# A change to a kernel

A Trainium2 kernel in Tile for eight cores. Each change is traced through the code before it is run; then its result is given, and at the end why.

## The inputs

From the reference program:

~~~python
kernel_name = 'mk_vit_tower_cls_d1_tok_img1024_r4_543267'
~~~

The reference program's inputs, by name, type and shape, before any split over the cores:

~~~text
x: bfloat16 [32, 3, 96, 96]
cls_tok: bfloat16 [1, 1, 256]
L0_tok_cls_token: bfloat16 [1, 1, 256]
L0_tok_cls_pos_embedding: bfloat16 [1, 1, 256]
L0_tok_ln1_g: bfloat16 [768]
L0_tok_ln1_b: bfloat16 [768]
L0_tok_W: bfloat16 [768, 256]
L0_tok_bias: bfloat16 [256]
L0_tok_ln2_g: bfloat16 [256]
L0_tok_ln2_b: bfloat16 [256]
L0_attn_W: bfloat16 [768, 256]
L0_attn_b: bfloat16 [768]
L0_ffn_centroids: bfloat16 [8, 256]
L0_ffn_ln_g: bfloat16 [8, 256]
L0_ffn_ln_b: bfloat16 [8, 256]
L0_ffn_w1: bfloat16 [8, 1024, 256]
L0_ffn_b1: bfloat16 [8, 1024]
L0_ffn_w2: bfloat16 [8, 256, 1024]
L0_ffn_b2: bfloat16 [8, 256]
~~~

## The kernel

This version passes the check below.

~~~python
import numpy as np
import ml_dtypes
from concourse import mybir
import concourse.bass as bass
BF = mybir.dt.bfloat16
F32 = mybir.dt.float32
FR = mybir.dt.float32r
F16 = mybir.dt.float16
OP = mybir.AluOpType
ACTF = mybir.ActivationFunctionType
AX = mybir.AxisListType
G8 = [list(range(8))]
CORES = ("core_a", "core_b", "hbm")
EPS = 1e-5
CAP = 48
NB = CAP // 16
T = 38
def input_shard_spec():
    return {
        "x": (CORES, None, None, None),
        "L0_ffn_ln_g": (CORES, None),
        "L0_ffn_ln_b": (CORES, None),
        "L0_ffn_w1": (CORES, None, None),
        "L0_ffn_b1": (CORES, None),
        "L0_ffn_w2": (CORES, None, None),
    }
def _consts():
    pos = np.arange(36)
    hy, wx = pos // 6, pos % 6
    omega = (1.0 / np.float32(10000.0) ** (np.arange(64, dtype=np.float32) / np.float32(63))).astype(np.float32)
    xx = wx[:, None].astype(np.float32) * omega[None]
    yy = hy[:, None].astype(np.float32) * omega[None]
    pe36 = np.concatenate([np.sin(xx), np.cos(xx), np.sin(yy), np.cos(yy)], 1)
    pe = np.zeros((128, 256), np.float32)
    t_of = np.arange(128) % 64
    i_of = np.arange(128) // 64
    valid = t_of < T
    for i in range(2):
        pe[64 * i + 2:64 * i + 38] = pe36
    nd = np.zeros((2, 128), np.float32)
    for b in range(2):
        nd[b] = valid & ((t_of >= 2) | ((b == 0) & (i_of == 0)))
    dup = lambda b, p: t_of[p] < 2 and not (b == 0 and i_of[p] == 0)
    L = np.zeros((3, 128, 128), np.float32)
    for li, (bs, bd) in enumerate(((0, 0), (0, 1), (1, 1))):
        for p in range(128):
            if not valid[p]:
                continue
            if dup(bd, p):
                if t_of[p] == 1 and bs == 0:
                    L[li, 0, p] = 1.0
                continue
            for q in range(128):
                if nd[bs, q] and (bs < bd or q < p):
                    L[li, q, p] = 1.0
    mask = np.zeros((128, T), np.float32)
    maskt = np.zeros((128, T), np.float32)
    delta = np.zeros((128, T), np.float32)
    s_of = np.arange(T)
    for p in range(128):
        t = t_of[p]
        if t < T:
            mask[p] = np.where(s_of > t, -1e30, 0.0)
            maskt[p] = np.where(t > s_of, -1e30, 0.0)
            delta[p, t] = 1.0
    bones = (i_of[:, None] == i_of[None, :]).astype(np.float32)
    ind = np.zeros((128, 384), np.float32)
    patch = (t_of >= 2) & valid
    ind[0, 128:256] = patch
    ind[1, 256:384] = patch
    ind[2, 256:384] = t_of == 0
    ind[3, 256:384] = t_of == 1
    ind[4, 256:384] = t_of == 1
    pe_hi = pe.astype(ml_dtypes.bfloat16).astype(np.float32)
    pe_lo = pe - pe_hi
    row0 = np.zeros((128, 256), np.float32)
    row0[0, 0:128] = 1.0
    row0[0, 128:256] = ~valid
    e256 = np.tile(256.0 * np.arange(8), (128, 1))
    cb = np.concatenate([ind, pe_hi, pe_lo, row0, mask, maskt, delta, bones, L[0], L[1], L[2], nd[0][:, None], nd[1][:, None], e256], 1)
    kmask = np.zeros((128, 4), np.float32)
    for p in range(128):
        kmask[p, (p % 64) // 16] = 1.0
    cf = np.concatenate([kmask, (nd.T - 1.0) * 1e4, np.tile(np.arange(8.0), (128, 1)), np.eye(128)], 1)
    io = np.tile((256 * np.arange(8)[:, None] + np.arange(CAP)[None]).reshape(-1), (128, 1))
    return cb.astype(ml_dtypes.bfloat16), cf.astype(np.float32), io.astype(np.float16)
def kernel(tc, ins, outs):
    nc = tc.nc
    ET = mybir.EngineType
    with tc.sbuf_pool(name="sb", bufs=1) as pool, tc.psum_pool(name="ps", bufs=8) as pp:
        with tc.manual_schedule(engines={ET.PE, ET.DVE, ET.Activation}):
            _body(tc, nc, ins, outs, pool, pp)
def _body(tc, nc, ins, outs, pool, pp):
    ins = {k: v[(slice(None),) * len(v.shape)] for k, v in ins.items()}
    out = outs[0][:, :, :]
    cb_np, cf_np, io_np = _consts()
    cb_d = nc.inline_tensor(cb_np, name="cbf")
    cf_d = nc.inline_tensor(cf_np, name="cf32")
    io_d = nc.inline_tensor(io_np, name="cio")
    V, S, P, PE, Y = nc.vector, nc.scalar, nc.gpsimd, nc.tensor, nc.sync
    R2 = range(2)
    def sb(shape, dt, name):
        return pool.tile(shape, dt, name=name)
    def ps1(shape, dt, name):
        return pp.tile(shape, dt, name=name, tag="g")
    xt = sb([72, 16, 96], BF, "xt")
    xw = sb([72, 6, 16, 16], BF, "xw")
    idb = sb([128, 128], BF, "idb")
    W = sb([128, 2, 3, 256], BF, "W")
    NCB = cb_np.shape[1]
    cb = sb([128, NCB], BF, "cb")
    cf = sb([128, cf_np.shape[1]], F32, "cf")
    io = sb([128, 8 * CAP], F16, "io")
    wq = sb([128, 6, 256], BF, "wq")
    w1 = sb([128, 8, 256], BF, "w1")
    w2 = sb([128, 2, 1024], BF, "w2")
    gb1 = sb([128, 2, 2, 3], BF, "gb1")
    vec = sb([5, 256], BF, "vec")
    b2t = sb([8, 256], BF, "b2t")
    tbias = sb([1, 256], BF, "tbias")
    rows = sb([128, 768], BF, "rows")
    cen = sb([8, 256], BF, "cen")
    fgb = sb([128, 2, 2], BF, "fgb")
    fb1 = sb([128, 8], BF, "fb1")
    zb = sb([128, 512], BF, "zb")
    onesr = sb([128, 128], FR, "onesr")
    xT = sb([128, 6, 4, 64], FR, "xT")
    xsq = sb([128, 6, 4, 64], FR, "xsq")
    gW = sb([128, 6, 258], FR, "gW")
    V.memset(zb[:], 0.0)
    P.memset(idb[:], 0.0)
    P.affine_select(out=idb[:], in_=idb[:], compare_op=OP.not_equal, fill=1.0, base=0, pattern=[[-1, 128]], channel_multiplier=1)
    V.memset(rows[:], 0.0)
    Y.dma_start(out=xt[:], in_=ins["x"].rearrange("b c (h p) w -> (b c h) p w", p=16))
    S.dma_start(out=gb1[:, 0], in_=ins["L0_tok_ln1_g"].rearrange("(a q c) -> q a c", a=2, c=3))
    Y.dma_start(out=W[:], in_=ins["L0_tok_W"].rearrange("(a q c) d -> q a c d", a=2, c=3))
    S.dma_start(out=gb1[:, 1], in_=ins["L0_tok_ln1_b"].rearrange("(a q c) -> q a c", a=2, c=3))
    S.dma_start(out=tbias[:], in_=ins["L0_tok_bias"].unsqueeze(0))
    S.preload_act_table_set("natural_log_exp_and_others")
    Y.dma_start(out=cb[:], in_=cb_d[:, :])
    for j, (nm_, ap) in enumerate((("L0_tok_ln2_g", None), ("L0_tok_ln2_b", None), ("cls_tok", 0), ("L0_tok_cls_token", 0), ("L0_tok_cls_pos_embedding", 0))):
        P.dma_start(out=vec[j:j + 1], in_=ins[nm_].unsqueeze(0) if ap is None else ins[nm_][0])
    Y.dma_start(out=wq[:], in_=ins["L0_attn_W"].rearrange("(n p) c -> p n c", p=128))
    Y.dma_start(out=rows[0:1, 0:768], in_=ins["L0_attn_b"].unsqueeze(0))
    Y.dma_start(out=cf[:], in_=cf_d[:, :])
    Y.dma_start(out=fgb[:, 0, :], in_=ins["L0_ffn_ln_g"][0].rearrange("(n p) -> p n", p=128))
    Y.dma_start(out=fgb[:, 1, :], in_=ins["L0_ffn_ln_b"][0].rearrange("(n p) -> p n", p=128))
    Y.dma_start(out=w1[:], in_=ins["L0_ffn_w1"][0].rearrange("(n p) d -> p n d", p=128))
    Y.dma_start(out=cen[:], in_=ins["L0_ffn_centroids"])
    Y.dma_start(out=w2[:], in_=ins["L0_ffn_w2"][0].rearrange("(n p) f -> p n f", p=128))
    Y.dma_start(out=io[:], in_=io_d[:, :])
    Y.dma_start(out=fb1[:], in_=ins["L0_ffn_b1"][0].rearrange("(n p) -> p n", p=128))
    Y.dma_start(out=b2t[:], in_=ins["L0_ffn_b2"])
    o = 0
    def cut(n):
        nonlocal o
        o += n
        return cb[:, o - n:o]
    ind = cut(384)[0:5]
    peh, pel = cut(256), cut(256)
    e0 = cut(128)
    inv0 = cut(128)
    mask, maskt, delta = cut(T), cut(T), cut(T)
    bones = cut(128)
    Lm = [cut(128) for _ in range(3)]
    ndc = [cut(1), cut(1)]
    e256 = cut(8)
    kmask = cf[:, 0:4]
    ndb = cf[:, 4:6]
    e8 = cf[:, 6:14]
    idf = cf[:, 14:142]
    xTp = xT[:].rearrange("p c b t -> p (c b) t")
    xsp = xsq[:].rearrange("p c b t -> p (c b) t")
    V.memset(xTp[:, :, 0:2].bitcast(F32), 0.0)
    V.memset(xTp[:, :, 38:64].bitcast(F32), 0.0)
    V.memset(xsp[:, :, 0:2].bitcast(F32), 0.0)
    V.memset(xsp[:, :, 38:64].bitcast(F32), 0.0)
    V.memset(onesr[:].bitcast(F32), 1.0)
    V.memset(gW[:, :, 256:258].bitcast(F32), 1.0)
    epst = sb([128, 2], F32, "epst")
    onesb = sb([1, 128], BF, "onesb")
    V.memset(onesb[:], 1.0)
    V.memset(epst[:, 0:1], EPS)
    V.memset(epst[:, 1:2], EPS * EPS)
    Vt = [sb([128, 16, 17], BF, f"Vt{b}") for b in R2]
    pat = sb([128, 16, 17], BF, "pat")
    P.memset(pat[:], 0.0)
    P.memset(pat[0:1, :, 16:17], 1.0)
    for b in R2:
        P.memset(Vt[b][:, :, 16:17], 1.0)
    wi = [0]
    def warm(n, on=None, w=128):
        src = zb[:, 0:w] if on is None else on
        d = ps1([128, src.shape[1]], F32, f"warm{wi[0]}")
        wi[0] += 1
        for _ in range(n):
            PE.matmul(d[:], lhsT=zb[:, 0:128], rhs=src, start=True, stop=True)
    def bits(t):
        return t[:].bitcast(BF).rearrange("p (n two) -> p n two", two=2)[:, :, 1]
    warm(26)
    xps = [ps1([128, 3, 4, 36], F32, f"xps{a}") for a in range(2)]
    xtv = xt[:].rearrange("q p (w z) -> q w p z", w=6)
    V.tensor_copy(xw[:, 0:3], xtv[:, 0:3])
    V.tensor_copy(xw[:, 3:6], xtv[:, 3:6])
    g1f = sb([128, 6], F32, "g1f")
    S.copy(g1f[:], gb1[:, 0].rearrange("p a c -> p (a c)"))
    Wv = W[:].rearrange("p a c d -> p (a c) d")
    b1f = gb1[:, 1].rearrange("p a c -> p (a c)")
    for a in range(2):
        for w in range(6):
            PE.matmul(xps[a][:, :, :, w::6].rearrange("p c b h -> p b c h"), lhsT=xw[:, w, a * 8:a * 8 + 8].rearrange("q p z -> q (p z)"),
                      rhs=idb[0:72, 0:72], start=True, stop=True)
        if a == 0:
            warm(2)
    ccp = ps1([128, 256], F32, "ccp")
    def pe_cc(ks):
        for k in ks:
            PE.matmul(ccp[:], lhsT=b1f[:, k:k + 1].broadcast_to([128, 128]), rhs=Wv[:, k], start=(k == 0), stop=False)
    pe_cc((0, 1))
    def gwv(k):
        V.tensor_scalar(gW[:, k, 0:256], Wv[:, k], g1f[:, k:k + 1], None, OP.mult)
    def gws(k):
        S.activation(gW[:, k, 0:256], Wv[:, k], ACTF.Copy, scale=g1f[:, k:k + 1])
    def xte(k):
        V.tensor_copy(xT[:, 3 * k:3 * k + 3, :, 2:38], xps[k][:])
    def xse(k):
        S.activation(xsq[:, 3 * k:3 * k + 3, :, 2:38], xps[k][:], ACTF.Square)
    P.tensor_scalar(gW[:, 2, 0:256], Wv[:, 2], g1f[:, 2:3], None, OP.mult)
    gwv(0), gwv(1), xte(0), xte(1)
    gws(3), gws(4), gws(5)
    cbs = sb([128, 256], F32, "cbs")
    xse(0)
    xse(1)
    def rsq(dst, var, eps=None, scale=1.0, bias=0.0):
        S.activation(dst, var, ACTF.Ln, bias=epst[:, 0:1] if eps is None else eps, scale=scale)
        S.activation(dst, dst, ACTF.Exp, scale=-0.5, bias=bias)
    def each(shape, dt, name):
        return [sb(shape, dt, f"{name}{b}") for b in R2]
    F = [128, 256]
    C1 = [128, 1]
    nm, msq, var, r1, r2, ra = (each(C1, F32, n) for n in ("nm", "msq", "var", "r1", "r2", "ra"))
    epm = each(C1, F32, "epm")
    u, z, wg, h, att, h1 = (each(F, F32, n) for n in ("u", "z", "wg", "h", "att", "hh"))
    st = [[sb([128, 6], F32, f"st{s}{b}") for b in R2] for s in range(3)]
    mv = [[sb([128, 2], F32, f"mv{s}{b}") for b in R2] for s in range(2)]
    xs0 = each(F, BF, "xs0")
    xsT = each([128, 2, 128], BF, "xsT")
    q = each([128, 2, 128], BF, "q")
    k_ = each([128, 2, 128], BF, "k")
    km = each([128, 4, 2, 128], BF, "km")
    WT = sb([128, 2, 768], BF, "WT")
    wps = {}
    def pe_wt(c):
        wps[c] = ps1([128, 768], BF, f"wps{c}")
        for n in range(6):
            PE.transpose(wps[c][:, n * 128:(n + 1) * 128], wq[:, n, c * 128:(c + 1) * 128], idb[:])
    yps, xp, qp, kp, vp = {}, {}, {}, {}, {}
    qps = {}
    def xTb(t, k, b):
        return t[:, k, 2 * b:2 * b + 2].rearrange("p i t -> p (i t)")
    def pe_y(b):
        yps[b] = ps1([128, 258], F32, f"yps{b}")
        for k in range(6):
            PE.matmul(yps[b][:], lhsT=xTb(xT, k, b), rhs=gW[:, k], start=(k == 0), stop=(k == 5))
    def pe_q(b):
        qps[b] = ps1([128, 128], F32, f"qps{b}")
        for k in range(6):
            PE.matmul(qps[b][:], lhsT=xTb(xsq, k, b), rhs=onesr[:], start=(k == 0), stop=(k == 5))
    csp = ps1([128, 256], F32, "csp")
    csb = sb([128, 256], F32, "csb")
    for j, k in enumerate((0, 3, 1, 4, 2, 5)):
        PE.matmul(csp[:], lhsT=onesr[:], rhs=gW[:, k, 0:256], start=(j == 0), stop=(j == 5))
    S.activation(csb[:], csp[:], ACTF.Copy, scale=-1.0 / 768)
    pe_y(0)
    pe_q(0)
    pe_cc((2, 3, 4, 5))
    PE.matmul(ccp[:], lhsT=onesb[:], rhs=tbias[:], start=False, stop=True)
    gbp = ps1([128, 2, 256], F32, "gbp")
    PE.matmul(gbp[:, 0], lhsT=ind[:, 128:256], rhs=vec[:], start=True, stop=True)
    PE.matmul(gbp[:, 1], lhsT=ind[:, 256:384], rhs=vec[:], start=True, stop=False)
    PE.matmul(gbp[:, 1], lhsT=idb[:], rhs=peh, start=False, stop=False)
    PE.matmul(gbp[:, 1], lhsT=idb[:], rhs=pel, start=False, stop=True)
    pe_y(1)
    pe_q(1)
    mrp = ps1([1, 128], F32, "mrp")
    for k in range(6):
        PE.matmul(mrp[:], lhsT=onesr[:, 0:1], rhs=xTb(xT, k, 1), start=(k == 0), stop=(k == 5))
    csr = sb([1, 256], FR, "csr")
    mrs = sb([1, 128], FR, "mrs")
    pe_wt(0)
    drep = sb([128, T, 8], BF, "drep")
    P.tensor_copy(drep[:], delta.unsqueeze(2).broadcast_to([128, T, 8]))
    fgf = sb([128, 2], F32, "fgf")
    P.tensor_copy(fgf[:], fgb[:, 0])
    fb1f = sb([128, 8], F32, "fb1f")
    cenm = sb([8, 1], F32, "cenm")
    cens = sb([8, 256], F32, "cens")
    cenc = sb([8, 256], F32, "cenc")
    w1u = sb([128, 2, 1024], BF, "w1u")
    w1T = sb([128, 2, 1024], BF, "w1T")
    w2T = sb([128, 8, 256], BF, "w2T")
    wp1, wp2 = {}, {}
    def pe_w1(c):
        wp1[c] = ps1([128, 1024], BF, f"w1p{c}")
        for n in range(8):
            PE.transpose(wp1[c][:, n * 128:(n + 1) * 128], w1[:, n, c * 128:(c + 1) * 128], idb[:])
    def pe_w2(hh):
        wp2[hh] = ps1([128, 4, 256], BF, f"w2p{hh}")
        for n in range(4):
            for c in range(2):
                PE.transpose(wp2[hh][:, n, c * 128:(c + 1) * 128], w2[:, c, (hh * 4 + n) * 128:(hh * 4 + n + 1) * 128], idb[:])
    def s_msq(b):
        S.activation(msq[b][:], yps[b][:, 256:257], ACTF.Square, scale=1.0 / 768)
    def v_nm(b):
        V.tensor_copy(nm[b][:], yps[b][:, 256:257])
    def v_var(b):
        V.tensor_scalar(epm[b][:], msq[b][:], -1.0, EPS, OP.mult, OP.add)
        V.scalar_tensor_tensor(var[b][:], qps[b][:, 0:1], 1.0 / 768, msq[b][:], OP.mult, OP.max)
    def v_u(b):
        V.scalar_tensor_tensor(u[b][:], csb[:], nm[b][:], yps[b][:, 0:256], OP.mult, OP.add)
    def r_ln1(b):
        rsq(r1[b][:], var[b][:], eps=epm[b][:])
    def v_z(b):
        V.scalar_tensor_tensor(z[b][:], u[0][:] if b == 0 else yps[1][:, 0:256], r1[b][:], cbs[:], OP.mult, OP.add)
    def v_bs(s, b, t):
        V.bn_stats(st[s][b][:], t)
    def v_ba(s, b):
        V.bn_aggr(mv[s][b][:], st[s][b][:])
    def v_w(b):
        V.scalar_tensor_tensor(wg[b][:], z[b][:], mv[0][b][:, 0:1], GB[:, 0], OP.subtract, OP.mult)
    def v_h(b):
        V.scalar_tensor_tensor(h[b][:], wg[b][:], r2[b][:], GB[:, 1], OP.mult, OP.add)
    def v_xs0(b):
        V.tensor_scalar(xs0[b][:], h[b][:], mv[1][b][:, 0:1], ra[b][:], OP.subtract, OP.mult)
    def pe_xp(b):
        xp[b] = ps1([128, 2, 128], BF, f"xp{b}")
        for c in range(2):
            PE.transpose(xp[b][:, c], xs0[b][:, c * 128:(c + 1) * 128], idb[:])
    def ev_w1(eng, c, lo, hi):
        (V.tensor_copy if eng is V else S.copy)(w1u[:, c, lo:hi], wp1[c][:, lo:hi])
    def sc_w1(c):
        P.tensor_scalar(w1T[:, c], w1u[:, c], fgf[:, c:c + 1], None, OP.mult)
    GB = sb([128, 2, 256], F32, "GB")
    s_msq(0)
    v_nm(0)
    v_var(0)
    r_ln1(0)
    S.copy(cbs[:], ccp[:])
    v_u(0)
    S.copy(GB[:], gbp[:])
    S.activation(csr[:], csp[0:1, :], ACTF.Copy, scale=-1.0 / 768)
    v_z(0)
    v_bs(0, 0, z[0][:])
    s_msq(1)
    S.copy(mrs[:], mrp[:])
    PE.matmul(yps[1][:, 0:256], lhsT=mrs[:], rhs=csr[:], start=False, stop=True, skip_group_check=True)
    pe_wt(1)
    pe_w1(0)
    pe_w1(1)
    v_ba(0, 0)
    rsq(r2[0][:], mv[0][0][:, 1:2])
    v_w(0)
    warm(2, bits(wg[0]))
    v_var(1)
    r_ln1(1)
    v_h(0)
    S.copy(WT[:, 0], wps[0][:])
    S.copy(WT[:, 1], wps[1][:])
    v_z(1)
    warm(2, bits(z[1]))
    v_bs(1, 0, h[0][:])
    warm(2, bits(h[0]))
    v_bs(0, 1, z[1][:])
    v_ba(1, 0)
    rsq(ra[0][:], mv[1][0][:, 1:2])
    v_ba(0, 1)
    rsq(r2[1][:], mv[0][1][:, 1:2])
    v_w(1)
    warm(2, bits(wg[1]))
    v_xs0(0)
    pe_xp(0)
    v_h(1)
    S.copy(xsT[0][:], xp[0][:])
    v_bs(1, 1, h[1][:])
    v_ba(1, 1)
    rsq(ra[1][:], mv[1][1][:, 1:2])
    v_xs0(1)
    def pe_qk(b):
        kp[b] = ps1([128, 2, 128], F32, f"kp{b}")
        qp[b] = ps1([128, 2, 128], F32, f"qp{b}")
        for n in (2, 3, 0, 1):
            dst = (qp if n < 2 else kp)[b][:, n % 2]
            PE.matmul(dst, lhsT=rows[:, n * 128:(n + 1) * 128], rhs=e0, start=True, stop=False)
            for c in range(2):
                PE.matmul(dst, lhsT=WT[:, c, n * 128:(n + 1) * 128], rhs=xsT[b][:, c], start=False, stop=(c == 1))
    def pe_v(b):
        vp[b] = ps1([128, 256], F32, f"vp{b}")
        PE.matmul(vp[b][:], lhsT=e0, rhs=rows[:, 512:768], start=True, stop=False)
        for c in range(2):
            PE.matmul(vp[b][:], lhsT=xsT[b][:, c], rhs=WT[:, c, 512:768], start=False, stop=(c == 1))
    def s_Vt(b):
        S.copy(Vt[b][:, :, 0:16], vp[b][:].rearrange("p (h d) -> p h d", d=16))
    def v_km(b, v):
        V.tensor_scalar(km[b][:, v], k_[b][:], kmask[:, v:v + 1], None, OP.mult)
    def s_km(b):
        S.activation(km[b][:, 0], k_[b][:], ACTF.Copy, scale=kmask[:, 0:1])
    mrep = mask.unsqueeze(1).broadcast_to([128, 8, T])
    mtrep = maskt.unsqueeze(1).broadcast_to([128, 8, T])
    sps, stp, negm, Dm, PT = {}, {}, {}, {}, {}
    def pe_M(tab, b, r):
        t = tab[b, r] = ps1([128, 304], F32, f"{'s' if tab is sps else 't'}ps{b}{r}")
        PE.matmul(t[:], lhsT=idb[:], rhs=mrep if tab is sps else mtrep, start=True, stop=False, skip_group_check=True)
    def pe_S(b, r):
        rs = slice(64 * r, 64 * r + 64)
        t = sps[b, r]
        for hf in range(2):
            for i in range(2):
                os_ = slice(64 * i, 64 * i + 64)
                PE.matmul(t[os_, hf * 152:hf * 152 + 152], lhsT=q[b][rs, hf, os_], rhs=km[b][rs, :, hf, 64 * i:64 * i + T],
                          start=False, stop=(hf == 1), skip_group_check=True)
    def v_max(b, r):
        negm[b, r] = sb([128, 8], BF, f"negm{b}{r}")
        V.tensor_reduce(negm[b, r][:], sps[b, r][:].rearrange("p (a s) -> p a s", s=T), AX.X, OP.max, negate=True)
    def v_D(b, r):
        Dm[b, r] = sb([128, T, 8], BF, f"D{b}{r}")
        V.tensor_tensor(Dm[b, r][:], drep[:], negm[b, r][:].unsqueeze(1).broadcast_to([128, T, 8]), OP.mult)
    def pe_ST(b, r):
        rs = slice(64 * r, 64 * r + 64)
        t = stp[b, r]
        for hf in range(2):
            for i in range(2):
                os_ = slice(64 * i, 64 * i + 64)
                for v in range(4):
                    PE.matmul(t[os_, hf * 152 + v * T:hf * 152 + (v + 1) * T], lhsT=km[b][rs, v, hf, os_], rhs=q[b][rs, hf, 64 * i:64 * i + T],
                              start=False, stop=False, skip_group_check=True)
    def pe_D(b, r):
        t = stp[b, r]
        PE.matmul(t[:], lhsT=bones, rhs=Dm[b, r][:].rearrange("p t a -> p a t"), start=False, stop=True, skip_group_check=True)
    def s_exp(b, r):
        t = stp[b, r]
        PT[b, r] = sb([128, 8, T], BF, f"PT{b}{r}")
        S.activation(PT[b, r][:].rearrange("p a t -> p (a t)"), t[:], ACTF.Exp, scale=0.25)
    ops = {}
    def pe_AV(b, rr=(0, 1)):
        if -1 in rr:
            ops[b] = ps1([128, 272], F32, f"op{b}")
            PE.matmul(ops[b][:], lhsT=inv0, rhs=pat[:].rearrange("p h d -> p (h d)"), start=True, stop=False, skip_group_check=True)
        op = ops[b]
        for r in rr:
            for i in range(2 if r >= 0 else 0):
                ks = slice(64 * i, 64 * i + T)
                for rem in range(8):
                    hf, v = divmod(rem, 4)
                    hd = hf * 8 + r * 4 + v
                    PE.matmul(op[ks, hd * 17:hd * 17 + 17], lhsT=PT[b, r][ks, rem], rhs=Vt[b][ks, hd], start=False, stop=True, skip_group_check=True)
    rc = each([128, 16], F32, "rc")
    def v_att(b, j):
        oi = ops[b][:].rearrange("p (h d) -> p h d", d=17)
        if j == 0:
            V.reciprocal(rc[b][:], oi[:, :, 16])
        elif j == 1:
            V.tensor_tensor(att[b][:].rearrange("p (h d) -> p h d", d=16), oi[:, :, 0:16], rc[b][:].unsqueeze(2).broadcast_to([128, 16, 16]), OP.mult)
        else:
            (P if b == 0 else V).tensor_tensor(h1[b][:], h[b][:], att[b][:], OP.add)
    cT = sb([128, 2, 8], F32, "cT")
    def pe_cent():
        for c in range(2):
            PE.transpose(cTp[:, c], cenc[:, c * 128:(c + 1) * 128], idf[0:8, 0:8])
    pe_qk(0)
    S.copy(k_[0][:], kp[0][:])
    S.copy(q[0][:], qp[0][:])
    pe_M(sps, 0, 0), pe_M(sps, 0, 1)
    pe_xp(1)
    for v in (1, 2):
        v_km(0, v)
    V.tensor_copy(xsT[1][:], xp[1][:])
    v_km(0, 3)
    s_km(0)
    pe_v(0)
    s_Vt(0)
    pe_M(sps, 1, 0), pe_M(sps, 1, 1)
    pe_S(0, 0)
    pe_S(0, 1)
    ev_w1(S, 0, 0, 1024)
    sc_w1(0)
    v_max(0, 0)
    v_max(0, 1)
    pe_qk(1)
    S.copy(k_[1][:], kp[1][:])
    S.copy(q[1][:], qp[1][:])
    s_km(1)
    for v in (1, 2, 3):
        v_km(1, v)
    v_D(0, 0)
    v_D(0, 1)
    pe_M(stp, 0, 0), pe_M(stp, 0, 1)
    pe_ST(0, 0)
    pe_ST(0, 1)
    pe_v(1)
    s_Vt(1)
    S.activation(cens[:], cen[:], ACTF.Copy, scale=-1.0 / 256, accum_out=cenm[:])
    P.tensor_scalar(cenc[:], cen[:], cenm[:], None, OP.add)
    pe_S(1, 0)
    pe_S(1, 1)
    pe_D(0, 0)
    s_exp(0, 0)
    pe_D(0, 1)
    s_exp(0, 1)
    v_max(1, 0)
    v_max(1, 1)
    v_D(1, 0)
    v_D(1, 1)
    pe_M(stp, 1, 0), pe_M(stp, 1, 1)
    pe_ST(1, 0)
    pe_ST(1, 1)
    pe_AV(0, (-1,))
    pe_D(1, 0)
    s_exp(1, 0)
    pe_D(1, 1)
    s_exp(1, 1)
    pe_AV(0, (0, 1))
    v_att(0, 0)
    v_att(0, 1)
    pe_AV(1, (-1, 0))
    pe_AV(1, (1,))
    v_att(0, 2)
    v_att(1, 0)
    v_att(1, 1)
    cTp = ps1([128, 2, 8], F32, "cTp")
    pe_cent()
    V.tensor_copy(cT[:], cTp[:])
    S.activation(w1T[:, 1], wp1[1][:], ACTF.Copy, scale=fgf[:, 1:2])
    ev_w1(S, 1, 0, 1024)
    warm(3, w=512)
    mx8 = sb([128, 2, 8], F32, "mx8")
    mx = mx8[:, :, 0]
    ix8 = sb([128, 2, 8], mybir.dt.uint32, "ix8")
    lv = sb([128, 2, 2], F32, "lv")
    s2 = sb([128, 2], F32, "s2")
    slot = sb([128, 2], F32, "slot")
    hT = each([128, 2, 128], F32, "hT")
    ge = each([128, 8], F32, "ge")
    t1 = each([128, 8], F32, "tt")
    m2 = each(C1, F32, "mm")
    ns2 = each(C1, F32, "ns2")
    oh = each([128, 8], BF, "oh")
    Pm = each([128, 8 * CAP], BF, "Pm")
    xn = each(F, BF, "xn")
    base = each(F, F32, "base")
    hp, rawp, posp = {}, {}, {}
    def pe_hT(b):
        hp[b] = ps1([128, 2, 128], F32, f"hp{b}")
        for c in range(2):
            PE.transpose(hp[b][:, c], h1[b][:, c * 128:(c + 1) * 128], idf)
        S.copy(hT[b][:], hp[b][:])
    def pe_raw(b):
        rawp[b] = ps1([128, 8], F32, f"rawp{b}")
        for c in range(2):
            PE.matmul(rawp[b][:], lhsT=hT[b][:, c], rhs=cT[:, c], start=(c == 0), stop=(c == 1))
    def v_bn3(b):
        V.bn_stats(st[2][b][:], h1[b][:])
    def v_lv(b):
        V.bn_aggr(lv[:, b], st[2][b][:])
    def v_oh(b, j):
        if j == 0:
            V.max(mx8[:, b], rawp[b][:])
        elif j == 1:
            V.max_index(ix8[:, b], mx8[:, b], rawp[b][:])
        else:
            V.tensor_tensor(oh[b][:], e8, ix8[:, b, 0:1].broadcast_to([128, 8]), OP.is_equal)
    def pe_pos(b):
        posp[b] = ps1([128, 8], F32, f"posp{b}")
        PE.matmul(posp[b][:], lhsT=idb[:], rhs=e256, start=True, stop=False)
        if b == 1:
            PE.matmul(posp[b][:], lhsT=Lm[1], rhs=oh[0][:], start=False, stop=False)
        PE.matmul(posp[b][:], lhsT=Lm[2 * b], rhs=oh[b][:], start=False, stop=True)
    def v_slot(b, j):
        if j == 0:
            V.tensor_tensor_reduce(out=t1[b][:], in0=oh[b][:], in1=posp[b][:], scale=1.0, scalar=0.0, op0=OP.mult, op1=OP.add, accum_out=slot[:, b:b + 1])
        else:
            V.tensor_scalar(Pm[b][:], io[:], slot[:, b:b + 1], None, OP.is_equal)
    def pe_b1():
        b1p = ps1([128, 8], F32, "b1p")
        for f in range(8):
            for c in range(2):
                PE.matmul(b1p[:, f:f + 1], lhsT=w1u[:, c, f * 128:(f + 1) * 128], rhs=fgb[:, 1, c:c + 1], start=(c == 0), stop=(c == 1))
        return b1p
    def s_rs2():
        S.activation(s2[:], lv[:, :, 1], ACTF.Ln, bias=epst[:, 1:2], scale=1.0 + EPS)
        for b in R2:
            S.activation(s2[:, b:b + 1], s2[:, b:b + 1], ACTF.Exp, scale=-0.5, bias=ndb[:, b:b + 1])
    def v_ns2(b):
        V.scalar_tensor_tensor(ns2[b][:], lv[:, b, 0:1], -1.0, s2[:, b:b + 1], OP.mult, OP.mult)
    def s_xn(b):
        S.activation(xn[b][:], h1[b][:], ACTF.Identity, scale=s2[:, b:b + 1], bias=ns2[b][:])
    dp = {}
    pe_hT(0)
    v_att(1, 2)
    v_bn3(1)
    v_bn3(0)
    v_lv(1)
    v_lv(0)
    pe_hT(1)
    warm(1, w=512)
    pe_raw(0)
    pe_raw(1)
    s_rs2()
    v_oh(0, 0)
    v_oh(0, 1)
    v_ns2(0)
    v_oh(1, 0)
    v_ns2(1)
    v_oh(1, 1)
    v_oh(0, 2)
    v_oh(1, 2)
    warm(1, w=256)
    pe_pos(0)
    pe_pos(1)
    s_xn(0)
    s_xn(1)
    v_slot(0, 0)
    v_slot(1, 0)
    v_slot(0, 1)
    v_slot(1, 1)
    cntp = ps1([128, 8], F32, "cntp")
    PE.matmul(cntp[:], lhsT=ndc[0].broadcast_to([128, 128]), rhs=oh[0][:], start=True, stop=False)
    PE.matmul(cntp[:], lhsT=ndc[1].broadcast_to([128, 128]), rhs=oh[1][:], start=False, stop=True)
    pe_w2(0)
    S.copy(w2T[:, 0:4], wp2[0][:])
    cmx = sb([128, 1], F32, "cmx")
    send = [sb([128, 8, CAP], BF, "send0"), sb([128, 8, CAP + 2], BF, "send1")]
    V.tensor_reduce(cmx[:], cntp[:], AX.X, OP.max)
    V.tensor_copy(send[1][:, :, CAP:CAP + 2], cmx[:].unsqueeze(2).broadcast_to([128, 8, 2]))
    for c in R2:
        dp[c] = ps1([128, 8 * CAP], F32, f"dp{c}")
        for b in R2:
            PE.matmul(dp[c][:], lhsT=xn[b][:, c * 128:(c + 1) * 128], rhs=Pm[b][:], start=(b == 0), stop=(b == 1))
    b1p = pe_b1()
    recv = [sb([128, 8, CAP], BF, "recv0"), sb([128, 8, CAP + 2], BF, "recv1")]
    ysend = [sb([128, 256], BF, f"ysend{k}") for k in range(NB)]
    yr = [sb([128, 256], BF, f"yr{k}") for k in range(NB)]
    fin = each([128, 8, 256], BF, "fin")
    mine = each(F, BF, "mine")
    def extra(r):
        pmx, sx = [], sb([128, 2], F32, f"x{r}slot")
        V.tensor_scalar(sx[:], slot[:], float(-CAP * r), None, OP.add)
        for b in R2:
            pmx.append(sb([128, 8 * CAP], BF, f"x{r}Pm{b}"))
            V.tensor_scalar(pmx[b][:], io[:], sx[:, b:b + 1], None, OP.is_equal)
        sendx = sb([128, 8, 2 * CAP], BF, f"x{r}send")
        recvx = sb([128, 8, 2 * CAP], BF, f"x{r}recv")
        for c in R2:
            dpx = ps1([128, 8 * CAP], F32, f"x{r}dp{c}")
            for b in R2:
                PE.matmul(dpx[:], lhsT=xn[b][:, c * 128:(c + 1) * 128], rhs=pmx[b][:], start=(b == 0), stop=(b == 1))
            V.tensor_copy(sendx[:, :, c * CAP:(c + 1) * CAP], dpx[:].rearrange("p (e j) -> p e j", j=CAP))
        with tc.collective(replica_groups=G8, shared_outs=[recvx[:]], sems=1) as cc:
            n = cc.remote_dma_broadcast_einops(recvx[:], sendx[:], remote_sem=cc.sems[0], rearrange="R p S f -> S p R f")
            cc.wait_inc(cc.sems[0], n, acquire=[recvx[:]])
        hidx = sb([128, 8, 8 * CAP], BF, f"x{r}hid")
        for f in range(8):
            fpx = ps1([128, 8 * CAP], F32, f"x{r}fp{f}")
            for c in R2:
                PE.matmul(fpx[:], lhsT=w1T[:, c, f * 128:(f + 1) * 128], rhs=recvx[:, :, c * CAP:(c + 1) * CAP], start=(c == 0), stop=(c == 1))
            V.tensor_scalar(hidx[:, f], fpx[:], fb1f[:, f:f + 1], 0.0, OP.add, OP.max)
        ysx = sb([128, NB, 256], BF, f"x{r}ys")
        yrx = sb([128, NB, 256], BF, f"x{r}yr")
        for k in range(NB):
            ypx = ps1([128, 256], F32, f"x{r}yp{k}")
            for f in range(8):
                PE.matmul(ypx[:], lhsT=hidx[:, f].rearrange("p (q k) -> p k q", k=NB)[:, k], rhs=w2T[:, f], start=(f == 0), stop=(f == 7))
            V.tensor_copy(ysx[:, k], ypx[:])
        with tc.collective(replica_groups=G8, shared_outs=[yrx[:]], sems=1) as cc:
            n = cc.remote_dma_broadcast_einops(yrx[:], ysx[:], remote_sem=cc.sems[0], rearrange="R (S a) k d -> S (R a) k d")
            cc.wait_inc(cc.sems[0], n, acquire=[yrx[:]])
        for b in R2:
            ptx = ps1([128, NB, 128], BF, f"x{r}pt{b}")
            for k in range(NB):
                PE.transpose(ptx[:, k], pmx[b][:].rearrange("p (q k) -> p k q", k=NB)[:, k], idb[:])
            pmtx = sb([128, NB, 128], BF, f"x{r}pmt{b}")
            V.tensor_copy(pmtx[:], ptx[:])
            fox = ps1([128, 256], F32, f"x{r}fo{b}")
            for k in range(NB):
                PE.matmul(fox[:], lhsT=pmtx[:, k], rhs=yrx[:, k], start=(k == 0), stop=(k == NB - 1))
            V.scalar_tensor_tensor(mine[b][:], fox[:], alpha[:, b:b + 1], mine[b][:], OP.mult, OP.add)
    with tc.collective(replica_groups=G8, shared_outs=[recv[0][:], recv[1][:]] + [t[:] for t in yr] + [t[:] for t in fin], sems=6 + NB) as cc:
        sems = cc.sems
        for c in range(2):
            dst = send[c][:, :, 0:CAP]
            src = dp[c][:].rearrange("p (e j) -> p e j", j=CAP)
            if c == 0:
                V.tensor_copy(dst, src)
            else:
                S.copy(dst, src)
        nr = [cc.remote_dma_broadcast_einops(recv[c][:], send[c][:], remote_sem=sems[0 if c == 0 else 5 + NB], rearrange="R p S f -> S p R f") for c in R2]
        for c in R2:
            cc.wait_inc(sems[0 if c == 0 else 5 + NB], nr[c], acquire=[recv[c][:]])
        flag = sb([1, 1], mybir.dt.int32, "flag")
        r3 = sb([128, 2], F32, "r3")
        alpha = sb([128, 2], F32, "alpha")
        nr3 = sb([128, 2], F32, "nr3")
        def tail(f):
            if f == 0:
                rsq(r3[:], lv[:, :, 1])
            elif f == 2:
                V.tensor_tensor(alpha[:], mx, r3[:], OP.mult)
                V.tensor_scalar(alpha[:], alpha[:], -80.0, None, OP.max)
                V.scalar_tensor_tensor(nr3[:], lv[:, :, 0], -1.0, r3[:], OP.mult, OP.mult)
                V.tensor_scalar(r3[:], r3[:], 1.0, None, OP.add)
            elif f == 3:
                S.activation(alpha[:], alpha[:], ACTF.Exp, scale=-1.0)
            elif f == 4:
                V.tensor_scalar(alpha[:], alpha[:], 1.0, None, OP.add)
                V.reciprocal(alpha[:], alpha[:])
            elif f == 7:
                S.copy(PmT[:], ptp[:])
        V.tensor_tensor(fb1f[:], b1p[:], fb1[:], OP.add)
        pe_w2(1)
        S.copy(w2T[:, 4:8], wp2[1][:])
        ptp = ps1([128, 2, NB, 128], BF, "ptp")
        for b in R2:
            for k in range(NB):
                PE.transpose(ptp[:, b, k], Pm[b][:].rearrange("p (q k) -> p k q", k=NB)[:, k], idb[:])
        PmT = sb([128, 2, NB, 128], BF, "PmT")
        ohp = ps1([8, 2, 128], BF, "ohp")
        for b in R2:
            PE.transpose(ohp[:, b], oh[b][:], idb[:])
        ohT = sb([8, 2, 128], BF, "ohT")
        V.tensor_copy(ohT[:], ohp[:])
        hid = sb([128, 8, 8, CAP], BF, "hid")
        yp = {}
        fps = {}
        def pe_w1f(f, c):
            if c == 0:
                fps[f] = ps1([128, 8 * CAP], F32, f"fp{f}")
            PE.matmul(fps[f][:], lhsT=w1T[:, c, f * 128:(f + 1) * 128], rhs=recv[c][:, :, 0:CAP], start=(c == 0), stop=(c == 1))
        def ev_f(f):
            hv = hid[:, f].rearrange("p r j -> p (r j)")
            if f % 2 == 0:
                V.tensor_scalar(hv, fps[f][:], fb1f[:, f:f + 1], 0.0, OP.add, OP.max)
            else:
                S.activation(hv, fps[f][:], ACTF.Relu, bias=fb1f[:, f:f + 1])
        def pe_y2(k, f):
            if f == 0:
                yp[k] = ps1([128, 256], F32, f"yp{k}")
            PE.matmul(yp[k][:], lhsT=hid[:, f].rearrange("p r j -> p (r j)").rearrange("p (q k) -> p k q", k=NB)[:, k], rhs=w2T[:, f], start=(f == 0), stop=(f == 7))
        nk = {}
        def send_y(k):
            (V.tensor_copy if k != 1 else S.copy)(ysend[k][:], yp[k][:])
            nk[k] = cc.remote_dma_broadcast_einops(yr[k][:], ysend[k][:], remote_sem=sems[5 + k], rearrange="R (S a) d -> S (R a) d")
        for f in (0, 1):
            pe_w1f(f, 0)
        for f in range(8):
            if f > 1:
                pe_w1f(f, 0)
            pe_w1f(f, 1)
            ev_f(f)
            tail(f)
            if f >= 3:
                pe_y2(0, f - 3)
        flagf = sb([1, 1], F32, "flagf")
        V.tensor_reduce(flagf[:], recv[1][0:1, :, CAP], AX.X, OP.max)
        V.tensor_copy(flag[:], flagf[:])
        for b in R2:
            S.activation(base[b][:], h1[b][:], ACTF.Identity, scale=r3[:, b:b + 1], bias=nr3[:, b:b + 1])
        for f in range(2):
            pe_y2(1, f)
        for f in range(5, 8):
            pe_y2(0, f)
        send_y(0)
        for f in range(2, 8):
            pe_y2(1, f)
        send_y(1)
        for f in range(8):
            pe_y2(2, f)
        send_y(2)
        ov_ = out.rearrange("(r b i) t d -> b i t r d", i=2, b=2)
        ns = []
        fo = [ps1([128, 256], F32, f"fo{b}") for b in R2]
        for b in R2:
            PE.matmul(fo[b][:], lhsT=ohT[:, b], rhs=b2t[:], start=True, stop=False)
        for k in range(NB):
            cc.wait_inc(sems[5 + k], nk[k], acquire=[yr[k][:]])
            for b in R2:
                PE.matmul(fo[b][:], lhsT=PmT[:, b, k], rhs=yr[k][:], start=False, stop=(k == NB - 1))
        for b in R2:
            V.scalar_tensor_tensor(mine[b][:], fo[b][:], alpha[:, b:b + 1], base[b][:], OP.mult, OP.add)
            for i in R2:
                sl = slice(64 * i, 64 * i + T)
                ns.append(cc.remote_dma_broadcast_einops(fin[b][sl], mine[b][sl], remote_sem=sems[1 + 2 * b + i], repeat="R p f -> S p R f"))
        for b in R2:
            for i in R2:
                cc.wait_inc(sems[1 + 2 * b + i], ns[2 * b + i], acquire=[fin[b][64 * i:64 * i + T]])
                Y.dma_start(out=ov_[b, i], in_=fin[b][64 * i:64 * i + T])
    cnt = nc.values_load(flag[0:1, 0:1], min_val=0, max_val=146)
    with tc.If(cnt > CAP):
        extra(1)
        with tc.If(cnt > 2 * CAP):
            extra(2)
            with tc.If(cnt > 3 * CAP):
                extra(3)
        fin2 = each([128, 8, 256], BF, "finx")
        for b in R2:
            with tc.collective(replica_groups=G8, shared_outs=[fin2[b][:]], sems=1) as cc:
                n = cc.remote_dma_broadcast_einops(fin2[b][:], mine[b][:], remote_sem=cc.sems[0], repeat="R p f -> S p R f")
                cc.wait_inc(cc.sems[0], n, acquire=[fin2[b][:]])
            for i in R2:
                Y.dma_start(out=ov_[b, i], in_=fin2[b][64 * i:64 * i + T])
~~~

## The check

Each version is built for the chip and then run in the instruction-level simulator with its race detector on. The run must end, and the outputs must be finite and agree with the reference within bounds. A version can fail by a data race, a semaphore race, a deadlock, NaN or inf, wrong values, a read of memory that it has not written, or a refusal by the build. The simulator fills memory that was never written with NaN and refuses most reads of bytes that still belong to an earlier tile. Tile gives a tile its slot at its first write; tiles of one tag take their slots in the order in which the code first writes them, while other ready work may be reordered; a deadlock over slots is found when the kernel is built. The race detector takes semaphore waits and drains, with what follows from them, as order. Queue order serves between TensorE's matmuls and transposes, except in the row-tile case below; on another engine it does not order a compute instruction's write after an earlier compute instruction's read, whatever the distance. It also counts as data races, when nothing orders them, two engines on one PSUM bank and 32-partition quadrant, reads included; two matmuls from different row tiles of one tiling mode into one bank and quadrant; and two Pool instructions in which different Q7 cores both read or both write the same 16 partitions, the cores being counted from each operand's start partition. A wait on an engine's compute instruction covers its earlier compute instructions. Most reads of SBUF or PSUM bytes last written under another tensor's name are refused, padding included.

## Change 1, to the kernel above

~~~diff
--- before.py
+++ after.py
@@ -134,12 +134,18 @@
     Y.dma_start(out=xt[:], in_=ins["x"].rearrange("b c (h p) w -> (b c h) p w", p=16))
     S.dma_start(out=gb1[:, 0], in_=ins["L0_tok_ln1_g"].rearrange("(a q c) -> q a c", a=2, c=3))
     Y.dma_start(out=W[:], in_=ins["L0_tok_W"].rearrange("(a q c) d -> q a c d", a=2, c=3))
-    S.dma_start(out=gb1[:, 1], in_=ins["L0_tok_ln1_b"].rearrange("(a q c) -> q a c", a=2, c=3))
-    S.dma_start(out=tbias[:], in_=ins["L0_tok_bias"].unsqueeze(0))
+    g1f = sb([128, 6], F32, "g1f")
+    Wv = W[:].rearrange("p a c d -> p (a c) d")
     S.preload_act_table_set("natural_log_exp_and_others")
+    Y.dma_start(out=gb1[:, 1], in_=ins["L0_tok_ln1_b"].rearrange("(a q c) -> q a c", a=2, c=3))
     Y.dma_start(out=cb[:], in_=cb_d[:, :])
-    for j, (nm_, ap) in enumerate((("L0_tok_ln2_g", None), ("L0_tok_ln2_b", None), ("cls_tok", 0), ("L0_tok_cls_token", 0), ("L0_tok_cls_pos_embedding", 0))):
+    VEC = (("L0_tok_ln2_g", None), ("L0_tok_ln2_b", None), ("cls_tok", 0), ("L0_tok_cls_token", 0), ("L0_tok_cls_pos_embedding", 0))
+    def load_vec(j):
+        nm_, ap = VEC[j]
         P.dma_start(out=vec[j:j + 1], in_=ins[nm_].unsqueeze(0) if ap is None else ins[nm_][0])
+    for j in range(3):
+        load_vec(j)
+    Y.dma_start(out=tbias[:], in_=ins["L0_tok_bias"].unsqueeze(0))
     Y.dma_start(out=wq[:], in_=ins["L0_attn_W"].rearrange("(n p) c -> p n c", p=128))
     Y.dma_start(out=rows[0:1, 0:768], in_=ins["L0_attn_b"].unsqueeze(0))
     Y.dma_start(out=cf[:], in_=cf_d[:, :])
@@ -200,23 +206,18 @@
     warm(26)
     xps = [ps1([128, 3, 4, 36], F32, f"xps{a}") for a in range(2)]
     xtv = xt[:].rearrange("q p (w z) -> q w p z", w=6)
-    V.tensor_copy(xw[:, 0:3], xtv[:, 0:3])
-    V.tensor_copy(xw[:, 3:6], xtv[:, 3:6])
-    g1f = sb([128, 6], F32, "g1f")
+    V.tensor_copy(xw[:, 0:4], xtv[:, 0:4])
+    S.copy(xw[:, 4:6], xtv[:, 4:6])
     S.copy(g1f[:], gb1[:, 0].rearrange("p a c -> p (a c)"))
-    Wv = W[:].rearrange("p a c d -> p (a c) d")
     b1f = gb1[:, 1].rearrange("p a c -> p (a c)")
     for a in range(2):
         for w in range(6):
             PE.matmul(xps[a][:, :, :, w::6].rearrange("p c b h -> p b c h"), lhsT=xw[:, w, a * 8:a * 8 + 8].rearrange("q p z -> q (p z)"),
                       rhs=idb[0:72, 0:72], start=True, stop=True)
-        if a == 0:
-            warm(2)
     ccp = ps1([128, 256], F32, "ccp")
     def pe_cc(ks):
         for k in ks:
             PE.matmul(ccp[:], lhsT=b1f[:, k:k + 1].broadcast_to([128, 128]), rhs=Wv[:, k], start=(k == 0), stop=False)
-    pe_cc((0, 1))
     def gwv(k):
         V.tensor_scalar(gW[:, k, 0:256], Wv[:, k], g1f[:, k:k + 1], None, OP.mult)
     def gws(k):
@@ -226,11 +227,11 @@
     def xse(k):
         S.activation(xsq[:, 3 * k:3 * k + 3, :, 2:38], xps[k][:], ACTF.Square)
     P.tensor_scalar(gW[:, 2, 0:256], Wv[:, 2], g1f[:, 2:3], None, OP.mult)
-    gwv(0), gwv(1), xte(0), xte(1)
-    gws(3), gws(4), gws(5)
+    load_vec(3)
+    load_vec(4)
+    xte(0), gwv(0), gwv(1), xte(1), gwv(5)
     cbs = sb([128, 256], F32, "cbs")
-    xse(0)
-    xse(1)
+    xse(0), gws(3), gws(4), xse(1)
     def rsq(dst, var, eps=None, scale=1.0, bias=0.0):
         S.activation(dst, var, ACTF.Ln, bias=epst[:, 0:1] if eps is None else eps, scale=scale)
         S.activation(dst, dst, ACTF.Exp, scale=-0.5, bias=bias)
@@ -268,11 +269,23 @@
             PE.matmul(qps[b][:], lhsT=xTb(xsq, k, b), rhs=onesr[:], start=(k == 0), stop=(k == 5))
     csp = ps1([128, 256], F32, "csp")
     csb = sb([128, 256], F32, "csb")
-    for j, k in enumerate((0, 3, 1, 4, 2, 5)):
-        PE.matmul(csp[:], lhsT=onesr[:], rhs=gW[:, k, 0:256], start=(j == 0), stop=(j == 5))
+    g1b = gb1[:, 0].rearrange("p a c -> p (a c)")
+    def pe_cs(k):
+        PE.matmul(csp[:], lhsT=g1b[:, k:k + 1].broadcast_to([128, 128]), rhs=Wv[:, k], start=(k == 0), stop=(k == 5))
+    def pe_y0(k):
+        PE.matmul(yps[0][:], lhsT=xTb(xT, k, 0), rhs=gW[:, k], start=(k == 0), stop=(k == 5))
+    def pe_q0(k):
+        PE.matmul(qps[0][:], lhsT=xTb(xsq, k, 0), rhs=onesr[:], start=(k == 0), stop=(k == 5))
+    yps[0] = ps1([128, 258], F32, "yps0")
+    qps[0] = ps1([128, 128], F32, "qps0")
+    for k in range(6):
+        pe_cs(k)
     S.activation(csb[:], csp[:], ACTF.Copy, scale=-1.0 / 768)
-    pe_y(0)
-    pe_q(0)
+    pe_q0(0), pe_q0(1), pe_q0(2)
+    pe_y0(0), pe_y0(1), pe_y0(2)
+    pe_cc((0, 1))
+    pe_y0(3), pe_y0(4), pe_y0(5)
+    pe_q0(3), pe_q0(4), pe_q0(5)
     pe_cc((2, 3, 4, 5))
     PE.matmul(ccp[:], lhsT=onesb[:], rhs=tbias[:], start=False, stop=True)
     gbp = ps1([128, 2, 256], F32, "gbp")
@@ -281,13 +294,12 @@
     PE.matmul(gbp[:, 1], lhsT=idb[:], rhs=peh, start=False, stop=False)
     PE.matmul(gbp[:, 1], lhsT=idb[:], rhs=pel, start=False, stop=True)
     pe_y(1)
-    pe_q(1)
     mrp = ps1([1, 128], F32, "mrp")
     for k in range(6):
         PE.matmul(mrp[:], lhsT=onesr[:, 0:1], rhs=xTb(xT, k, 1), start=(k == 0), stop=(k == 5))
+    pe_q(1)
     csr = sb([1, 256], FR, "csr")
     mrs = sb([1, 128], FR, "mrs")
-    pe_wt(0)
     drep = sb([128, T, 8], BF, "drep")
     P.tensor_copy(drep[:], delta.unsqueeze(2).broadcast_to([128, T, 8]))
     fgf = sb([128, 2], F32, "fgf")
@@ -321,7 +333,7 @@
     def r_ln1(b):
         rsq(r1[b][:], var[b][:], eps=epm[b][:])
     def v_z(b):
-        V.scalar_tensor_tensor(z[b][:], u[0][:] if b == 0 else yps[1][:, 0:256], r1[b][:], cbs[:], OP.mult, OP.add)
+        V.scalar_tensor_tensor(z[b][:], u[0][:] if b == 0 else yps[1][:, 0:256], r1[b][:], ccp[:] if b == 0 else cbs[:], OP.mult, OP.add)
     def v_bs(s, b, t):
         V.bn_stats(st[s][b][:], t)
     def v_ba(s, b):
@@ -345,15 +357,16 @@
     v_nm(0)
     v_var(0)
     r_ln1(0)
+    v_u(0)
+    S.activation(csr[:], csp[0:1, :], ACTF.Copy, scale=-1.0 / 768)
+    S.copy(GB[:], gbp[:])
     S.copy(cbs[:], ccp[:])
-    v_u(0)
-    S.copy(GB[:], gbp[:])
-    S.activation(csr[:], csp[0:1, :], ACTF.Copy, scale=-1.0 / 768)
     v_z(0)
     v_bs(0, 0, z[0][:])
     s_msq(1)
     S.copy(mrs[:], mrp[:])
     PE.matmul(yps[1][:, 0:256], lhsT=mrs[:], rhs=csr[:], start=False, stop=True, skip_group_check=True)
+    pe_wt(0)
     pe_wt(1)
     pe_w1(0)
     pe_w1(1)
@@ -364,15 +377,15 @@
     v_var(1)
     r_ln1(1)
     v_h(0)
-    S.copy(WT[:, 0], wps[0][:])
-    S.copy(WT[:, 1], wps[1][:])
+    v_bs(1, 0, h[0][:])
+    warm(2, bits(h[0]))
+    v_ba(1, 0)
     v_z(1)
     warm(2, bits(z[1]))
-    v_bs(1, 0, h[0][:])
-    warm(2, bits(h[0]))
+    S.copy(WT[:, 0], wps[0][:])
+    rsq(ra[0][:], mv[1][0][:, 1:2])
+    S.copy(WT[:, 1], wps[1][:])
     v_bs(0, 1, z[1][:])
-    v_ba(1, 0)
-    rsq(ra[0][:], mv[1][0][:, 1:2])
     v_ba(0, 1)
     rsq(r2[1][:], mv[0][1][:, 1:2])
     v_w(1)
~~~

### Trace

1. Hunks in order.
 - Loads: the `gb1[:, 1]` and `tbias` DMAs move from S to Y. `g1f` and `Wv` are named earlier. The five `vec` DMAs on P become three, then two more after the `gW[:, 2]` scaling.
 - `xw` is split 0:4 on V and 4:6 on S. A two-matmul warm-up and the early `pe_cc((0, 1))` go.
 - The `gW` slices are re-dealt: 0, 1, 5 on V, 2 on P, 3, 4 on S. The `xte`/`xse` order changes.
 - `csp` is now built from `g1b` and `Wv`. `yps[0]`, `qps[0]` and `ccp` accumulate interleaved.
 - `pe_q(1)` goes after `mrp`. `pe_wt(0)` goes after the correction matmul into `yps[1]`.
 - `v_z(0)` reads `ccp` directly. Copies, `v_bs`, `v_ba`, warm-ups and `rsq(ra[0])` are reordered.

2. Names and loads. `g1f` is written once, by `S.copy(g1f[:], gb1[:, 0]...)`, before `gwv`, `gws` and the P scaling are traced. `W` and `gb1` are each written by DMAs issued above every reader. `load_vec(0..2)` and later `load_vec(3)`, `load_vec(4)` fill rows 0 to 4 of `vec`. All five are traced before `PE.matmul(gbp[:, 0], lhsT=ind[:, 128:256], rhs=vec[:]...)`, so that matmul gets a dependency on each. The DMAs moved to Y neither cast nor transpose, since `gb1` and `tbias` keep the tiles they had before. `V.memset(rows[:], 0.0)` still precedes the `rows` DMA. No unwritten byte appears here.

3. `xw`. Does a matmul read a slice that S has not filled? `S.copy(xw[:, 4:6], xtv[:, 4:6])` stands before the loop with w = 4, 5, and slices 0:4 and 4:6 are disjoint and complete. The shapes agree: [72, 2, 16, 16] on both sides. ACT reaches this copy right after the table preload, needing only the `xt` DMA.

4. `csp` values. Before: ones times `gW` summed over p and k, where `gW` = g·W. Now: `lhsT=g1b[:, k:k + 1].broadcast_to([128, 128])` times `Wv[:, k]`, so each output row is the sum over p of g·W for that k, accumulated with start at k = 0 and stop at k = 5. It is the same sum in every row, so `csp[0:1, :]` for `csr` holds too. Both operands are bf16 and the output is fp32 PSUM, the form `pe_cc` uses with `b1f`. Could rounding differ from `gW` in float32r? A product of two bf16 numbers has at most 16 significand bits. Any rounding of `gW` would enter only multiplied by the row mean and averaged over 768 terms, which is small beside the bf16 stages downstream.

5. Interleaved groups. PSUM order of first writes: `warm0`, `xps0`, `xps1`, `csp`, `qps0`, `yps0`, `ccp`, `gbp`. That is eight banks, each at most 2 KiB (`yps0` 1032 bytes, `gbp` 2048). The Trainium skill says `first_mm` clears bits over its own 2 KiB bank on the quadrants written; each open group has its own bank. Middle trip: `pe_y0(2)`, then `pe_cc((0, 1))` with start at k = 0, then `pe_y0(3)` with start False into an untouched bank. The last, `pe_y0(5)` and `pe_q0(5)`, come before `pe_cc((2, 3, 4, 5))` and the `tbias` matmul. All sums stay complete.

6. Slots past eight. `yps1` needs a ninth slot: `warm0` is done after its 26 matmuls. `mrp` and `qps1` take the two slots left by `xps0` and `xps1` after `xte` and `xse`. Can those stall? V runs `xte(0), gwv(0), gwv(1), xte(1), gwv(5)`; S runs `xse(0), gws(3), gws(4), xse(1)`. `gwv(0)` needs `W` and `g1f`, the latter made by S before `xse(0)`. No ring forms.
 Then PE reaches the correction into `yps[1]`, needing `csr` and `mrs`. S reaches them through `csb`, `s_msq(0)`, `r_ln1(0)`, `csr`, `GB`, `cbs`, `s_msq(1)`, whose PE inputs `csp`, `yps0`, `ccp`, `gbp`, `yps1`, `mrp` and `qps0` are all earlier on PE.
 The four tiles `wps0`, `wps1`, `w1p0`, `w1p1` then draw on `csp`, `qps0`, `yps0`, `ccp`, `gbp` and `mrp`, six slots freed by S and V work not waiting on those four.

7. After that, `yps1`, `qps1` and the four weight tiles hold six slots, leaving two for warm-ups. PE: warm on `wg[0]`, on `h[0]`, on `z[1]`, on `wg[1]`, then `pe_xp(0)`. V: `v_w(0)`, `v_var(1)`, `v_h(0)`, `v_bs(1, 0)`, `v_ba(1, 0)`, `v_z(1)`, `v_bs(0, 1)`. S: `r2[0]`, `r_ln1(1)`, `WT[:, 0]`, `ra[0]`, `WT[:, 1]`, `r2[1]`. `v_z(1)` needs `r1[1]`, which S makes before the `WT` copies; `ra[0]` needs `v_ba(1, 0)`, which V makes before `v_z(1)`. All three lists advance together.

8. PSUM conflicts. `v_z(0)` now has V read `ccp` while `S.copy(cbs[:], ccp[:])` reads it too, one bank and all quadrants. Unordered, that would be a bank conflict. Both are accesses to the single tile `ccp`, and Tile orders same-bank pairs of two engines within a tensor, so V waits for S. S's copy does not depend on `z`, so nothing loops. `xte`/`xse` on `xps` is the same kind of pair. The later write to `yps[1]` waits for `s_msq(1)`, and `v_z(1)` comes after it.

9. Operands. `v_z(0)` takes `u[0]` from SBUF and `ccp` from PSUM, one PSUM tensor only. `v_z(1)` keeps `yps[1]` plus `cbs`. P touches only SBUF. Does `pe_y(1)` read a `gW` slice left out? 0, 1, 5 (V), 2 (P), 3, 4 (S) make six, and columns 256:258 come from the memset.

10. Weighing. No fault was met. The riskiest access is V reading `ccp` beside the copy to `cbs`. It closes because both go through the tile written by `PE.matmul(ccp[:], lhsT=onesb[:]...)`, whose two-engine accesses are serialised. The version is expected to pass.

Verdict before the run: it passes the check (chance of passing: 91 in 100).

### Result

The version passed the check.

## Why change 1 passed

A near version read memory that it had not written, or went out of bounds:

~~~text
concourse.bass_interp.WorkerFailure: Worker process crashed during simulation: 1 (exit code 1), 2 (exit code 1), 3 (exit code 1), 4 (exit code 1), 5 (exit code 1), 6 (exit code 1), 7 (exit code 1), 8 (exit code 1)
Worker 1 raised RuntimeError: Attempt to read data for sbuf tensor g1f_134 (id: 29) accessed memory that's uninitialized
(The other workers' errors are in this exception's `raised`, and on stderr.)
~~~

From that version to this one:

~~~diff
--- before.py
+++ after.py
@@ -140,8 +140,10 @@
     Y.dma_start(out=gb1[:, 1], in_=ins["L0_tok_ln1_b"].rearrange("(a q c) -> q a c", a=2, c=3))
     Y.dma_start(out=cb[:], in_=cb_d[:, :])
-    for j, (nm_, ap) in enumerate((("L0_tok_ln2_g", None), ("L0_tok_ln2_b", None), ("cls_tok", 0), ("L0_tok_cls_token", 0), ("L0_tok_cls_pos_embedding", 0))):
-        if j == 3:
-            P.tensor_scalar(gW[:, 2, 0:256], Wv[:, 2], g1f[:, 2:3], None, OP.mult)
+    VEC = (("L0_tok_ln2_g", None), ("L0_tok_ln2_b", None), ("cls_tok", 0), ("L0_tok_cls_token", 0), ("L0_tok_cls_pos_embedding", 0))
+    def load_vec(j):
+        nm_, ap = VEC[j]
         P.dma_start(out=vec[j:j + 1], in_=ins[nm_].unsqueeze(0) if ap is None else ins[nm_][0])
+    for j in range(3):
+        load_vec(j)
     Y.dma_start(out=tbias[:], in_=ins["L0_tok_bias"].unsqueeze(0))
     Y.dma_start(out=wq[:], in_=ins["L0_attn_W"].rearrange("(n p) c -> p n c", p=128))
@@ -225,4 +227,7 @@
     def xse(k):
         S.activation(xsq[:, 3 * k:3 * k + 3, :, 2:38], xps[k][:], ACTF.Square)
+    P.tensor_scalar(gW[:, 2, 0:256], Wv[:, 2], g1f[:, 2:3], None, OP.mult)
+    load_vec(3)
+    load_vec(4)
     xte(0), gwv(0), gwv(1), xte(1), gwv(5)
     cbs = sb([128, 256], F32, "cbs")
~~~

The easiest place to break was the Pool scaling of `gW[:, 2]`, which reads `g1f`. The change moves the `g1f` allocation up among the loads, but a `sb(...)` call writes nothing; the only writer is `S.copy(g1f[:], gb1[:, 0].rearrange("p a c -> p (a c)"))`, much further down. The near version traced `P.tensor_scalar(gW[:, 2, 0:256], Wv[:, 2], g1f[:, 2:3], None, OP.mult)` inside the `vec` load loop, at `j == 3`, above that copy. Tile takes dependencies from the order in which accesses are traced, so that read had no earlier write to depend on, and the simulator stopped with "sbuf tensor g1f_134 ... accessed memory that's uninitialized".

In this version the scaling stands after the copy, followed by `load_vec(3)` and `load_vec(4)`, so it waits for the copy. The two late `vec` rows are still traced before `PE.matmul(gbp[:, 0], lhsT=ind[:, 128:256], rhs=vec[:], start=True, stop=True)`.

Another new access is VectorE reading `ccp` in `v_z(0)` next to `S.copy(cbs[:], ccp[:])`: two engines on one PSUM bank; Tile serialises such a pair within one tensor. The rule on `g1f` comes from the code's order and the message.

The trace in hindsight. The forecast was right. Step 2 decided it: `g1f` is written by `S.copy` before the Pool scaling is traced, and all five `vec` rows before `gbp`. Step 8 closed the `ccp` pair.
Step 4 is false in one clause, "multiplied by the row mean and averaged over 768 terms": `csb` is `csp` times -1/768 and `nm` is the row's sum, so a rounding of `gW` enters multiplied by the row mean and summed over the 768 terms.
Step 6 is unsupported in part: "`mrp` and `qps1` take the two slots left by `xps0` and `xps1`". `yps1`, `mrp` and `qps1` are the ninth to eleventh tiles, and the three earlier tiles `warm0`, `xps0`, `xps1` do free three slots, but the code fixes no pairing of name to slot; the count holds.
The pass settles the doubts on slot deadlock and on the rebuilt `csp` sum within the check's bounds. The chip was not run.

To carry over. When a tile's allocation or a reader is moved up among loads in Tile code, check that the instruction that writes the tile is still traced before every reader; allocating it early supplies no data and no dependency.
